# A change to a kernel

A Trainium2 kernel in Tile for eight cores. Each change is traced through the code before it is run; then its result is given, and at the end why.

## The inputs

From the reference program:

~~~python
kernel_name = 'mk_xattn_ffn_d1_seqx_r4_3f722a'
~~~

The reference program's inputs, by name, type and shape, before any split over the cores:

~~~text
x: bfloat16 [4, 512, 256]
ctx_1024: bfloat16 [4, 512, 256]
L0_xattn_igate_kernel: bfloat16 [768, 8]
L0_xattn_igate_bias: bfloat16 [8]
L0_xattn_fgate_kernel: bfloat16 [768, 8]
L0_xattn_fgate_bias: bfloat16 [8]
L0_ffn_w_router: bfloat16 [256, 32]
L0_ffn_w_gate: bfloat16 [32, 256, 256]
L0_ffn_w_up: bfloat16 [32, 256, 256]
L0_ffn_w_down: bfloat16 [32, 256, 256]
~~~

## The kernel

This version passes the check below.

~~~python
import ml_dtypes
import numpy as np
from concourse import mybir
import concourse.bass as bass
from concourse.replica_groups import get_cc_xor_peer_info
dt = mybir.dt
AF = mybir.ActivationFunctionType
OP = mybir.AluOpType
AX = mybir.AxisListType
F32, BF, U32, F16 = dt.float32, dt.bfloat16, dt.uint32, dt.float16
GROUPS = [list(range(8))]
ALL = ("core_a", "core_b", "hbm")
NEG = -1.0e30
SQE = float(np.sqrt(32.0e-6))
LQS = float(np.log(1.0 / 32.0 ** 0.5))
def _const_a():
    j, i = np.arange(128)[:, None], np.arange(128)[None, :]
    c = np.zeros((128, 400), np.float32)
    c[:, 0:128] = j == i
    c[:, 128:256] = -(j <= i).astype(np.float32)
    c[:, 256:384] = np.where(j <= i, 0.0, -30000.0)
    for h in range(8):
        c[[64 + h, 96 + h], 384 + h] = 1.0
        c[[64 + h, 96 + h], 392 + h] = -1.0
    return c.astype(ml_dtypes.bfloat16)
def _const_b():
    blk = np.zeros((128, 8, 64), np.float32)
    e = np.zeros((128, 2, 4, 32), np.float32)
    for h in range(8):
        blk[[h, 32 + h], h] = 1.0
        blk[[64 + h, 96 + h], h] = -1.0
        e[[64 + h, 96 + h], h % 2, h // 2] = 1.0
    return np.concatenate([blk.reshape(128, 512), e.reshape(128, 256), -e.reshape(128, 256)], 1).astype(ml_dtypes.bfloat16)
def _const_c():
    j, i = np.arange(128)[:, None], np.arange(128)[None, :]
    u = (j < i).astype(np.float32)
    ui = (j <= i).astype(np.float32)
    e = np.arange(32)
    row = lambda v: np.broadcast_to(np.asarray(v, np.float32).reshape(1, -1), (128, np.size(v)))
    tab = np.where(e % 4 < 2, (e >> 2) * 160 + (e & 1) * 80, 1280 + (e & 1) * 640 + (e >> 2) * 80) - 1920
    reset = np.tile([0.0] + [1.0] * 7, 4)
    before = (np.arange(3)[None, :] < (np.arange(8) // 2)[:, None]).astype(np.float32)
    return np.concatenate([u - 1, ui - 1, u, ui, u, u, row(e), row(tab), row(np.arange(4) * 80 + 1), row(reset), row(before)], 1).astype(ml_dtypes.bfloat16)
def input_shard_spec():
    return {
        "x": (("core_a", "core_b"), None, None),
        "ctx_1024": (("core_a", "core_b"), None, None),
        "L0_ffn_w_gate": (ALL, None, None),
        "L0_ffn_w_up": (ALL, None, None),
        "L0_ffn_w_down": (ALL, None, None),
    }
def kernel(tc, ins, outs):
    nc = tc.nc
    V, S, T, P = nc.vector, nc.scalar, nc.tensor, nc.gpsimd
    x, ctx = ins["x"], ins["ctx_1024"]
    out = outs[0]
    pid = nc.partition_id()
    own = bass.ds(pid % 2, 1)
    with (
        tc.sbuf_pool(name="sb", bufs=1) as sb,
        tc.psum_pool(name="ps", bufs=2) as ps,
        tc.tile_pool(name="dr", bufs=1, space=bass.MemoryType.DRAM) as dr,
    ):
        def t(shape, dtype, name):
            return sb.tile(shape, dtype, name=name)
        def pt(shape, dtype, name, tag):
            return ps.tile(shape, dtype, name=name, tag=tag)
        dc = nc.inline_tensor(_const_c(), name="const_c")
        da = nc.inline_tensor(_const_a(), name="const_a")
        db = nc.inline_tensor(_const_b(), name="const_b")
        xin = t([128, 4, 256], BF, "xin")
        xsrc = x[0].rearrange("(n p) d -> p n d", p=128)
        nc.sync.dma_start(out=xin[:, 0:2], in_=xsrc[:, 0:2])
        nc.scalar.dma_start(out=xin[:, 2:4], in_=xsrc[:, 2:4])
        cin = t([128, 4, 256], BF, "cin")
        nc.sync.dma_start(out=cin[:], in_=ctx[0].rearrange("(n p) d -> p n d", p=128))
        S.preload_act_table_set("natural_log_exp_and_others")
        ca = t([128, 400], BF, "ca")
        nc.sync.dma_start(out=ca[:], in_=da[:, :])
        wi = t([128, 6, 8], BF, "wi")
        nc.sync.dma_start(out=wi[:], in_=ins["L0_xattn_igate_kernel"].rearrange("(k p) h -> p k h", p=128))
        wf = t([128, 6, 8], BF, "wf")
        nc.scalar.dma_start(out=wf[:], in_=ins["L0_xattn_fgate_kernel"].rearrange("(k p) h -> p k h", p=128))
        bias = t([1, 2, 8], BF, "bias")
        nc.sync.dma_start(out=bias[:, 0, :], in_=ins["L0_xattn_igate_bias"][None, :])
        nc.scalar.dma_start(out=bias[:, 1, :], in_=ins["L0_xattn_fgate_bias"][None, :])
        cb = t([128, 1024], BF, "cb")
        nc.sync.dma_start(out=cb[:], in_=db[:, :])
        RB = t([128, 4, 512], BF, "RB")
        nc.sync.dma_start(out=RB[0:64], in_=db[0:64, 0:512].unsqueeze(1).broadcast_to([64, 4, 512]))
        xo = t([128, 2, 256], BF, "xo")
        nc.sync.dma_start(out=xo[:], in_=x[0].rearrange("(a p c) d -> p a c d", a=2, c=2)[:, :, own, :].rearrange("p a c d -> p (a c) d"))
        wr = t([128, 2, 33], BF, "wr")
        P.memset(wr[:, :, 32:33], 1.0)
        nc.sync.dma_start(out=wr[:, :, 0:32], in_=ins["L0_ffn_w_router"].rearrange("(k p) e -> p k e", p=128))
        NC = 6 * 128 + 32 + 32 + 4 + 32 + 24
        cc_ = t([128, NC], BF, "cc_")
        nc.sync.dma_start(out=cc_[:], in_=dc[:, :])
        wg = t([128, 4, 2, 256], BF, "wg")
        nc.sync.dma_start(out=wg[:], in_=ins["L0_ffn_w_gate"].rearrange("e (k p) f -> p e k f", p=128))
        wu = t([128, 4, 2, 256], BF, "wu")
        nc.sync.dma_start(out=wu[:], in_=ins["L0_ffn_w_up"].rearrange("e (k p) f -> p e k f", p=128))
        wd = t([128, 4, 2, 256], BF, "wd")
        nc.sync.dma_start(out=wd[:], in_=ins["L0_ffn_w_down"].rearrange("e (k p) f -> p e k f", p=128))
        dz0 = nc.inline_tensor(np.zeros((128, 512), ml_dtypes.bfloat16), name="const_z")
        fall = [t([128, 4, 2, 256], BF, f"fall{a}") for a in range(2)]
        for a in range(2):
            nc.sync.dma_start(out=fall[a][:].rearrange("p b c f -> p b (c f)"), in_=dz0[:, :].unsqueeze(1).broadcast_to([128, 4, 512]))
        idb, nub, maskf, sel, nsel = ca[:, 0:128], ca[:, 128:256], ca[:, 256:384], ca[:, 384:392], ca[:, 392:400]
        blk = cb[:, 0:512]
        ehp = cb[:, 512:768].rearrange("p (r c) -> p r c", r=2)
        ehn = cb[:, 768:1024].rearrange("p (r c) -> p r c", r=2)
        onesb = t([128, 128], BF, "onesb")
        V.memset(onesb[:], 1.0)
        negb = t([128, 128], BF, "negb")
        V.memset(negb[:], -1.0)
        c_eps5 = t([128, 1], F32, "c_eps5")
        V.memset(c_eps5[:], 1e-5)
        c_eps6 = t([128, 1], F32, "c_eps6")
        V.memset(c_eps6[:], 1e-6)
        c_d = t([128, 1], F32, "c_d")
        V.memset(c_d[:], SQE * 1e-6)
        c_q = t([128, 1], F32, "c_q")
        V.memset(c_q[:], LQS)
        alh = t([128, 2, 4, 128], BF, "alh")
        V.memset(alh[:], 0.0)
        qbd = t([128, 4, 4, 2, 64], BF, "qbd")
        P.memset(qbd[:], 0.0)
        zf = t([128, 128], F32, "zf")
        P.memset(zf[:], 0.0)
        asp = t([128, 512], BF, "asp")
        P.memset(asp[64:128, :], 1.0)
        mS = t([128, 4, 33], BF, "mS")
        V.memset(mS[:], 0.0)
        for g in range(4):
            V.memset(mS[32 * g:32 * g + 32, g, :], 1.0)
        va = t([128, 4, 8, 33], BF, "va")
        P.memset(va[:, :, :, 32:33], 1.0)
        P.tensor_copy(va[:, :, :, 0:32], cin[:].rearrange("p n (h d) -> p n h d", h=8))
        W = t([128, 6, 2, 8], BF, "W")
        P.tensor_copy(W[:, :, 0, :].rearrange("p k (g r) -> p k g r", g=4), wi[:].rearrange("p k (r g) -> p k g r", g=4))
        P.tensor_copy(W[:, :, 1, :].rearrange("p k (g r) -> p k g r", g=4), wf[:].rearrange("p k (r g) -> p k g r", g=4))
        bp = t([1, 2, 8], BF, "bp")
        P.tensor_copy(bp[:].rearrange("p a (g r) -> p a g r", g=4), bias[:].rearrange("p a (r g) -> p a g r", g=4))
        tab_e = cc_[:, 768:800]
        tab_row = cc_[:, 800:832]
        tab4 = cc_[:, 832:836]
        reset = cc_[:, 836:868]
        before = cc_[:, 868:892].rearrange("p (k b) -> p k b", k=8)
        ub1, ui1 = cc_[:, 0:128], cc_[:, 128:256]
        stack = cc_[:, 256:768].rearrange("p (s c i) -> p s c i", s=2, c=2)
        msch = tc.manual_schedule(engines={mybir.EngineType.PE, mybir.EngineType.Activation, mybir.EngineType.DVE})
        msch.__enter__()
        st = t([128, 4, 6], F32, "st")
        mv = t([128, 4, 2], F32, "mv")
        rs = t([128, 4], F32, "rs")
        qn = t([128, 4, 256], BF, "qn")
        for f in range(2):
            n2 = slice(2 * f, 2 * f + 2)
            for n in (2 * f, 2 * f + 1):
                V.bn_stats(st[:, n, :], xin[:, n, :])
            for n in (2 * f, 2 * f + 1):
                V.bn_aggr(mv[:, n, :], st[:, n, :])
            S.activation(rs[:, n2], mv[:, n2, 1], AF.Ln, bias=c_eps5[:])
            S.activation(rs[:, n2], rs[:, n2], AF.Exp, scale=-0.5)
        for n in range(4):
            V.tensor_scalar(qn[:, n, :], xin[:, n, :], mv[:, n, 0:1], rs[:, n:n + 1], OP.subtract, OP.mult)
        kT = t([128, 2, 512], BF, "kT")
        for d in range(2):
            tp = pt([128, 512], BF, f"tc{d}", "w")
            for n in range(4):
                T.transpose(tp[:, n * 128:n * 128 + 128], cin[:, n, d * 128:d * 128 + 128], idb)
            S.copy(kT[:, d, :], tp[:])
        qT = t([128, 2, 512], BF, "qT")
        tq = [pt([128, 512], BF, f"tq{d}", "sc") for d in range(2)]
        for n in range(4):
            for d in range(2):
                T.transpose(tq[d][:, n * 128:n * 128 + 128], qn[:, n, d * 128:d * 128 + 128], idb)
        V.tensor_copy(qT[:, 0, :], tq[0][:])
        S.copy(qT[:, 1, :], tq[1][:])
        AT = pt([64, 512], F32, "AT", "s")
        GN = pt([128, 80], F32, "GN", "s")
        G = GN[:, 0:64].rearrange("p (n a h) -> p n a h", n=4, a=2)
        NL = GN[:, 64:80].rearrange("p (a h) -> p a h", a=2)
        T.matmul(GN[:, 0:64].rearrange("p (n c) -> p n c", n=4), lhsT=onesb[0:1, :], rhs=bp[:].rearrange("p a h -> p (a h)").unsqueeze(1).broadcast_to([1, 4, 16]), start=True, stop=False, skip_group_check=True)
        for n in range(4):
            g = GN[:, 16 * n:16 * n + 16]
            js = slice(n * 128, n * 128 + 128)
            for k in range(2):
                T.matmul(g, lhsT=kT[:, k, js], rhs=W[:, 2 + k].rearrange("p a h -> p (a h)"), start=False, stop=False, skip_group_check=True)
                T.matmul(g, lhsT=kT[:, k, js], rhs=W[:, 4 + k].rearrange("p a h -> p (a h)"), start=False, stop=False, skip_group_check=True)
        for k in range(2):
            for n in range(4):
                T.matmul(GN[:, 16 * n:16 * n + 16], lhsT=qT[:, k, n * 128:n * 128 + 128], rhs=W[:, k].rearrange("p a h -> p (a h)"), start=False, stop=(k == 1), skip_group_check=True)
        L = [None] * 4
        def mask_mm(n):
            L[n] = pt([128, 512], F32, f"L{n}", "w")
            T.matmul(L[n][:].rearrange("p (k i) -> p k i", k=8), lhsT=idb, rhs=mask[:].unsqueeze(1).broadcast_to([128, 8, 64]), start=True, stop=False)
        nuo = t([128, 64], BF, "nuo")
        P.tensor_copy(nuo[:], ca[:, 128:256].rearrange("p (q c) -> p q c", c=2)[:, :, own].rearrange("p q c -> p (q c)"))
        mask = t([128, 64], BF, "mask")
        P.tensor_copy(mask[:], ca[:, 256:384].rearrange("p (q c) -> p q c", c=2)[:, :, own].rearrange("p q c -> p (q c)"))
        qo = t([128, 2, 4, 64], BF, "qo")
        qv = qT[:].rearrange("p r (n q c) -> p r n q c", n=4, c=2)
        for g in range(4):
            gs = slice(32 * g, 32 * g + 32)
            (V if g < 2 else P).tensor_copy(qbd[gs, :, g, :, :], qv[gs, :, :, :, own].rearrange("p r n q c -> p n r (q c)"))
        P.tensor_copy(qo[:], qv[:, :, :, :, own].rearrange("p r n q c -> p r n (q c)"))
        Sc = [None] * 4
        def warm(o, k):
            w = o.shape[-1]
            for _ in range(k):
                T.matmul(o, lhsT=idb, rhs=kT[:, 0, 0:w], start=True, stop=True)
        Sc[0] = pt([128, 4, 2, 64], F32, "Sc0", "sc")
        wtile = Sc[0][:].rearrange("p g r i -> p (g r i)")
        mask_mm(0)
        mask_mm(1)
        az = t([128, 4, 8], F32, "az")
        S.activation(az[:], G[:, :, 1, :], AF.Abs)
        S.activation(az[:], az[:], AF.Exp, scale=-1.0)
        S.activation(az[:], az[:], AF.Ln, bias=1.0)
        lf = t([128, 4, 8], F32, "lf")
        V.scalar_tensor_tensor(lf[:], G[:, :, 1, :], 0.0, az[:], OP.min, OP.subtract)
        lfs = t([128, 2, 4, 8], BF, "lfs")
        V.tensor_copy(lfs[:, 0], lf[:])
        V.tensor_tensor(lfs[:, 1], lf[:], lfs[:, 0], OP.subtract)
        for s in range(2):
            T.matmul(G[:, :, 0, :], lhsT=nub, rhs=lfs[:, s], start=False, stop=False, skip_group_check=True)
            for J in range(3):
                T.matmul(G[:, J + 1:4, 0, :], lhsT=negb[:], rhs=lfs[:, s, J, :].unsqueeze(1).broadcast_to([128, 3 - J, 8]), start=False, stop=(s == 1), skip_group_check=True)
        warm(wtile, 1)
        lp = t([128, 2, 8], F32, "lp")
        P.tensor_tensor(lp[:, 0], lf[:, 0], lf[:, 1], OP.add)
        P.tensor_tensor(lp[:, 1], lp[:, 0], lf[:, 2], OP.add)
        lps = t([128, 2, 4, 8], BF, "lps")
        P.tensor_copy(lps[:, 0, 1, :], lf[:, 0])
        P.tensor_copy(lps[:, 0, 2:4, :], lp[:])
        P.tensor_tensor(lps[:, 1, 1, :], lf[:, 0], lps[:, 0, 1, :], OP.subtract)
        P.tensor_tensor(lps[:, 1, 2:4, :], lp[:], lps[:, 0, 2:4, :], OP.subtract)
        nws = t([128, 32], F32, "nws")
        ig = G[:, :, 0, :]
        al4 = alh[:].rearrange("p s n (q h) -> p s n q h", q=4)
        V.tensor_copy(al4[:, 0, :, 2:4, 0:8], ig.unsqueeze(2).broadcast_to([128, 4, 2, 8]))
        S.copy(al4[:, 0, :, 0, 0:8], ig)
        V.tensor_tensor(al4[:, 1, :, 1:4, 0:8], ig.unsqueeze(2).broadcast_to([128, 4, 3, 8]), al4[:, 0, :, 2:3, 0:8].broadcast_to([128, 4, 3, 8]), OP.subtract)
        AFt = pt([128, 512], F32, "AFt", "u")
        for s in range(2):
            for n in range(4):
                T.matmul(AFt[64:128, n * 128:n * 128 + 128], lhsT=alh[:, s, n, 64:128], rhs=idb, start=(s == 0 and n == 0), stop=(s == 1), skip_group_check=True)
        for s in range(2):
            for n in range(4):
                T.matmul(AT[:, n * 128:n * 128 + 128], lhsT=alh[:, s, n, 0:64], rhs=idb, start=(s == 0 and n == 0), stop=(s == 1), skip_group_check=True)
        def sc_mm(n):
            if Sc[n] is None:
                Sc[n] = pt([128, 4, 2, 64], F32, f"Sc{n}", "sc")
            for r in range(2):
                T.matmul(Sc[n][:, :, r, :], lhsT=kT[:, r, n * 128:n * 128 + 128], rhs=qbd[:, n, :, r, :], start=True, stop=True)
        WS = pt([128, 32], F32, "WS", "u")
        for d in range(2):
            T.matmul(WS[:], lhsT=negb[:], rhs=wr[:, d, 0:32], start=(d == 0), stop=(d == 1))
        sc_mm(0)
        sc_mm(1)
        ml = t([128, 512], F32, "ml")
        mlo = ml[:].rearrange("p (n q c) -> p n q c", n=4, c=2)[:, :, :, own].rearrange("p n q c -> p n (q c)")
        mle = ml[:].rearrange("p (n i) -> p n i", n=4)[:, 0:3, 127]
        Ms = t([128, 4, 64], BF, "Ms")
        Rs = t([128, 3], BF, "Rs")
        D = [t([128, 512], BF, f"D{n}") for n in range(4)]
        C = [t([128, 4, 2, 64], BF, f"C{n}") for n in range(4)]
        def scan(n):
            js = slice(n * 128, n * 128 + 128)
            ini = NEG if n == 0 else ml[64:128, n * 128 - 1:n * 128]
            V.tensor_tensor_scan(ml[64:128, js], zf[64:128, :], AFt[64:128, js], ini, OP.add, OP.max)
        def mhi(n):
            S.copy(Ms[64:128, n], mlo[64:128, n])
        def mlw(n):
            V.tensor_tensor(Ms[96:128, n], mlo[96:128, n], Ms[96:128, n], OP.subtract)
        def rbm(n):
            (P if n == 3 else V).tensor_tensor(RB[64:128, n, :].rearrange("p (k i) -> p k i", k=8), blk[64:128, :].rearrange("p (k i) -> p k i", k=8), Ms[64:128, n, :].unsqueeze(1).broadcast_to([64, 8, 64]), OP.mult)
        def rbl(n):
            if L[n] is None:
                mask_mm(n)
            T.matmul(L[n][:], lhsT=asp[:, n * 128:n * 128 + 128], rhs=RB[:, n, :], start=False, stop=True)
        def dexp(n):
            S.activation(D[n][:], L[n][:], AF.Exp, bias=c_q[:])
        def cmul(n):
            V.tensor_tensor(C[n][:].rearrange("p g r i -> p (g r i)"), Sc[n][:].rearrange("p g r i -> p (g r i)"), D[n][:], OP.mult)
        U = [pt([128, 264], F32, "U0", "u"), None]
        warm(U[0][:], 3)
        OFF = [0, 192, 320]
        eq = t([128, 2, 384], BF, "eq")
        qt = t([128, 2, 384], BF, "qt")
        Sb = t([128, 2, 3, 132], BF, "Sb")
        ke = t([128, 3, 256], BF, "ke")
        ee = t([128, 3, 8], BF, "ee")
        en = t([128, 2, 8], F32, "en")
        def diag(n):
            po = slice((n % 2) * 64, (n % 2) * 64 + 64)
            for h in range(8):
                T.matmul(U[n // 2][po, h * 33:h * 33 + 33], lhsT=C[n][:, h % 4, h // 4, :], rhs=va[:, n, h, :], start=(n == 0 and h == 0), stop=True, skip_group_check=True)
        def inter(n):
            po = slice((n % 2) * 64, (n % 2) * 64 + 64)
            for J in range(n):
                c0 = OFF[J] + 64 * (n - 1 - J)
                for r in range(2):
                    T.matmul(U[n // 2][po, r * 132:r * 132 + 132], lhsT=qt[:, r, c0:c0 + 64], rhs=Sb[:, r, J, :], start=(J == 0 and r == 0), stop=False, skip_group_check=True)
        def kexp(J):
            (V if J < 2 else P).tensor_tensor(
                ke[:, J].rearrange("p (r g d) -> p r g d", r=2, g=4),
                cin[:, J].rearrange("p (r g d) -> p r g d", r=2, g=4),
                ee[:, J].rearrange("p (g r) -> p r g", g=4).unsqueeze(3).broadcast_to([128, 2, 4, 32]), OP.mult)
        def eqexp(r):
            EQ = pt([128, 384], F32, f"EQ{r}", "s")
            for J in range(3):
                w = 64 * (3 - J)
                o = EQ[:, OFF[J]:OFF[J] + w]
                T.matmul(o, lhsT=ehn[64:128, r, :], rhs=Ms[64:128, J + 1:4, :].rearrange("p n i -> p (n i)"), start=True, stop=False)
                T.matmul(o, lhsT=ehp[64:128, r, :], rhs=Rs[64:128, J:J + 1].broadcast_to([64, w]), start=False, stop=True)
            S.activation(eq[:, r, :], EQ[:], AF.Exp, bias=c_q[:])
        def qscale(J):
            w = 64 * (3 - J)
            (V if J == 0 else P).tensor_tensor(qt[:, :, OFF[J]:OFF[J] + w], qo[:, :, J + 1:4, :].rearrange("p r n i -> p r (n i)"), eq[:, :, OFF[J]:OFF[J] + w], OP.mult)
        A = [None, None]
        def state(r):
            A[r] = pt([128, 3, 132], F32, f"A{r}", "s" if r else "u")
            for J in range(3):
                T.matmul(A[r][:, J, :], lhsT=ke[:, J, r * 128:r * 128 + 128], rhs=va[:, J, r * 4:r * 4 + 4, :].rearrange("p h d -> p (h d)"), start=True, stop=True)
        def smask(r):
            V.tensor_tensor(Sb[:, r], A[r][:], mS[:].rearrange("p g d -> p (g d)").unsqueeze(1).broadcast_to([128, 3, 132]), OP.mult)
        scan(0)
        mhi(0)
        scan(1)
        S.copy(asp[0:64, :], AT[0:64, :])
        mhi(1)
        S.activation(nws[:], WS[:], AF.Copy, scale=1.0 / 256)
        mlw(0)
        scan(2)
        mhi(2)
        rbm(0)
        rbl(0)
        dexp(0)
        V.tensor_copy(Rs[64:128, :], mle[64:128])
        mlw(1)
        V.tensor_tensor(Rs[96:128, :], mle[96:128], Rs[96:128, :], OP.subtract)
        scan(3)
        mhi(3)
        rbm(1)
        rbl(1)
        mlw(2)
        for J in range(3):
            T.matmul(G[:, J, 0, :], lhsT=Rs[64:128, J:J + 1].broadcast_to([64, 128]), rhs=nsel[64:128, :], start=False, stop=True, skip_group_check=True)
        S.activation(ee[:], G[:, 0:3, 0, :], AF.Exp)
        rbm(2)
        mlw(3)
        dexp(1)
        eqexp(0)
        cmul(0)
        kexp(0)
        kexp(1)
        kexp(2)
        for m in range(2):
            o = NL[m * 64:m * 64 + 64]
            for s in range(2):
                T.matmul(o, lhsT=nuo[:], rhs=lfs[:, s, m::2, :], start=False, stop=False, skip_group_check=True)
            for s in range(2):
                if m == 0:
                    T.matmul(o[:, 1, :], lhsT=negb[:, 0:64], rhs=lps[:, s, 2, :], start=False, stop=False, skip_group_check=True)
                else:
                    T.matmul(o, lhsT=negb[:, 0:64], rhs=lps[:, s, 1::2, :], start=False, stop=False, skip_group_check=True)
        for n in range(4):
            T.matmul(NL[(n % 2) * 64:(n % 2) * 64 + 64, n // 2, :], lhsT=Ms[64:128, n, :], rhs=nsel[64:128, :], start=False, stop=True, skip_group_check=True)
        S.activation(en[:], NL, AF.Exp)
        rbl(2)
        dexp(2)
        rbm(3)
        cmul(1)
        state(0)
        state(1)
        eqexp(1)
        rbl(3)
        dexp(3)
        sc_mm(2)
        diag(0)
        smask(0)
        smask(1)
        qscale(0)
        qscale(1)
        qscale(2)
        cmul(2)
        sc_mm(3)
        U[1] = pt([128, 264], F32, "U1", "u")
        inter(1)
        diag(1)
        inter(2)
        diag(2)
        io320 = t([128, 320], F16, "io320")
        P.iota(io320[:], pattern=[[1, 320]], base=1, channel_multiplier=0, allow_small_or_imprecise_dtypes=True)
        io4 = t([128, 4], BF, "io4")
        P.tensor_copy(io4[:], tab_e[:, bass.ds(pid * 4, 4)])
        bsel = t([128, 3], F32, "bsel")
        P.tensor_copy(bsel[:], before[:, bass.ds(pid, 1), :].rearrange("p k b -> p (k b)"))
        io8 = t([80, 8], F32, "io8")
        P.iota(io8[:], pattern=[[80, 8]], base=1, channel_multiplier=1, allow_small_or_imprecise_dtypes=True)
        wb = t([128, 3, 128], BF, "wb")
        for b in range(3):
            P.tensor_scalar(wb[:, b, :], onesb[:], bsel[:, b:b + 1], None, OP.mult)
        mC = t([128, 2, 128], BF, "mC")
        for k in range(2):
            P.tensor_copy(mC[:, k, :], stack[:, k, bass.ds(pid % 2, 1), :].rearrange("p c i -> p (c i)"))
        xt = t([128, 2, 256], BF, "xt")
        base = t([128, 2, 256], F32, "base")
        rt = t([128, 2], BF, "rt")
        gate = t([128, 2], F32, "gate")
        xall = [t([128, 8, 256], BF, f"xall{a}") for a in range(2)]
        rall = t([128, 4, 2, 2], BF, "rall")
        x1 = t([128, 2, 256], F32, "x1")
        xm = t([128, 2, 256], F32, "xm")
        den = t([128, 2, 8], F32, "den")
        ssq = t([128, 2, 8], F32, "ssq")
        fac = t([128, 2, 8], F32, "fac")
        mv2 = t([128, 2, 2], F32, "mv2")
        r2 = t([128, 2], F32, "r2")
        i8 = t([128, 2, 8], U32, "i8")
        m8 = t([128, 2, 8], F32, "m8")
        lgs = [None, None]
        def denom(r):
            u = U[r][:].rearrange("p (k g d) -> p k g d", k=2, g=4)[:, :, :, 32]
            d = den[:, r, :].rearrange("p (k g) -> p k g", k=2)
            V.scalar_tensor_tensor(d, u, -1.0, en[:, r, :].rearrange("p (g k) -> p k g", g=4), OP.mult, OP.max)
            V.scalar_tensor_tensor(d, d, 1e18, u, OP.min, OP.max)
            S.activation(den[:, r, :], den[:, r, :], AF.Square, scale=SQE, bias=c_d[:])
        sq = t([128, 2, 8, 32], F32, "sq")
        def square(r):
            S.activation(sq[:, r], U[r][:].rearrange("p (h d) -> p h d", h=8)[:, :, 0:32], AF.Square)
        cmul(3)
        inter(3)
        diag(3)
        msch.__exit__(None, None, None)
        msch = tc.manual_schedule(engines={mybir.EngineType.PE, mybir.EngineType.Activation, mybir.EngineType.DVE, mybir.EngineType.Pool})
        msch.__enter__()
        OHf = t([128, 4, 4, 32], BF, "OHf")
        F1 = t([128, 3, 2, 32], BF, "F1")
        F2 = t([128, 3, 32], BF, "F2")
        OHo = t([128, 2, 2, 32], BF, "OHo")
        rf = rall[:].rearrange("p b c a -> p (b c a)")
        with tc.collective(replica_groups=GROUPS, shared_outs=[xall[0][:], xall[1][:], rall[:]], sems=3) as cc:
            square(0)
            denom(0)
            V.tensor_reduce(ssq[:, 0, :], sq[:, 0], AX.X, OP.add)
            square(1)
            denom(1)
            V.tensor_reduce(ssq[:, 1, :], sq[:, 1], AX.X, OP.add)
            V.tensor_tensor(fac[:], ssq[:], den[:], OP.add)
            S.activation(fac[:], fac[:], AF.Ln, scale=1.0 / 32)
            S.activation(fac[:], fac[:], AF.Exp, scale=-0.5)
            for r in range(2):
                V.tensor_tensor(xm[:, r, :].rearrange("p (h d) -> p h d", h=8), U[r][:].rearrange("p (h d) -> p h d", h=8)[:, :, 0:32], fac[:, r, :].unsqueeze(2).broadcast_to([128, 8, 32]), OP.mult)
            x1b = t([128, 2, 256], BF, "x1b")
            tps = [pt([128, 2, 128], BF, f"tx{r}", "w") for r in range(2)]
            xT = t([128, 2, 2, 128], BF, "xT")
            for r in range(2):
                V.tensor_tensor(x1b[:, r, :], xm[:, r, :], xo[:, r, :], OP.add)
                for d in range(2):
                    T.transpose(tps[r][:, d, :], x1b[:, r, d * 128:d * 128 + 128], idb)
            for r in range(2):
                P.tensor_tensor(x1[:, r, :], xm[:, r, :], xo[:, r, :], OP.add)
            st2 = t([128, 2, 6], F32, "st2")
            for r in range(2):
                V.bn_stats(st2[:, r, :], x1[:, r, :])
            for r in range(2):
                V.bn_aggr(mv2[:, r, :], st2[:, r, :])
            lc = t([128, 2, 32], F32, "lc")
            for r in range(2):
                S.copy(xT[:, r], tps[r][:])
                lgs[r] = pt([128, 33], F32, f"lg{r}", "s")
                for d in range(2):
                    T.matmul(lgs[r][:], lhsT=xT[:, r, d, :], rhs=wr[:, d, :], start=(d == 0), stop=(d == 1))
            S.activation(r2[:], mv2[:, :, 1], AF.Ln, bias=c_eps5[:])
            S.activation(r2[:], r2[:], AF.Exp, scale=-0.5)
            for r in range(2):
                V.scalar_tensor_tensor(lc[:, r, :], nws[:], lgs[r][:, 32:33], lgs[r][:, 0:32], OP.mult, OP.add)
            for r in range(2):
                V.max(m8[:, r, :], lc[:, r, :])
            for r in range(2):
                V.max_index(i8[:, r, :], m8[:, r, :], lc[:, r, :])
            V.tensor_copy(rt[:], i8[:, :, 0])
            for r in range(2):
                V.tensor_scalar(xt[:, r, :], x1[:, r, :], mv2[:, r, 0:1], r2[:, r:r + 1], OP.subtract, OP.mult)
            ir = cc.remote_dma_broadcast_einops(rall[:].rearrange("p b c a -> p (b c) a"), rt[:], remote_sem=cc.sems[1], repeat="R p a -> S p R a")
            i0 = cc.remote_dma_broadcast_einops(xall[0][:], xt[:, 0, :], remote_sem=cc.sems[0], repeat="R p f -> S p R f")
            cc.wait_inc(cc.sems[1], ir, acquire=[rall[:]])
            i1 = cc.remote_dma_broadcast_einops(xall[1][:], xt[:, 1, :], remote_sem=cc.sems[2], repeat="R p f -> S p R f")
            P.tensor_tensor(OHf[:].rearrange("p b s e -> p (b s) e"), rf.unsqueeze(2).broadcast_to([128, 16, 32]), tab_e.unsqueeze(1).broadcast_to([128, 16, 32]), OP.subtract)
            nm = t([128, 2], F32, "nm")
            V.scalar_tensor_tensor(nm[:], m8[:, :, 0], -1.0, r2[:], OP.mult, OP.mult)
            pe = t([128, 2, 32], F32, "pe")
            sm = t([128, 2], F32, "sm")
            for r in range(2):
                S.activation(pe[:, r, :], lc[:, r, :], AF.Exp, scale=r2[:, r:r + 1], bias=nm[:, r:r + 1], accum_out=sm[:, r:r + 1])
            wt2 = pt([128, 512], F32, "wt2", "sc")
            dz = t([128, 2], F32, "dz")
            S.activation(dz[:], sm[:], AF.Silu)
            warm(wt2[:, 0:256], 11)
            cc.wait_inc(cc.sems[0], i0, acquire=[xall[0][:]])
            P.tensor_scalar(OHf[:], OHf[:], 0.0, None, OP.is_equal)
            cc.wait_inc(cc.sems[2], i1, acquire=[xall[1][:]])
        OH = t([128, 16, 4], BF, "OH")
        V.tensor_tensor(OH[:], rf.unsqueeze(2).broadcast_to([128, 16, 4]), io4[:].unsqueeze(1).broadcast_to([128, 16, 4]), OP.is_equal)
        ov5 = OH[:].rearrange("p (b c a) e -> p b c a e", b=4, c=2)
        E1 = t([128, 4, 4, 2], BF, "E1")
        V.tensor_tensor(E1[:].rearrange("p e b a -> p b a e"), ov5[:, :, 0], ov5[:, :, 1], OP.add)
        E2 = t([128, 32], BF, "E2")
        V.tensor_tensor_scan(E2[:], reset, E1[:].rearrange("p e b a -> p (e b a)"), 0.0, OP.mult, OP.add)
        PO = pt([128, 16, 4], F32, "PO", "w")
        po5 = PO[:].rearrange("p (b c a) e -> p b c a e", b=4, c=2)
        T.matmul(PO[:].rearrange("p s e -> p (s e)"), lhsT=ub1, rhs=OH[:].rearrange("p s e -> p (s e)"), start=True, stop=False, skip_group_check=True)
        T.matmul(po5[:, :, 0], lhsT=ub1, rhs=ov5[:, :, 1], start=False, stop=False, skip_group_check=True)
        T.matmul(po5[:, :, 1], lhsT=ui1, rhs=ov5[:, :, 0], start=False, stop=False, skip_group_check=True)
        for c in range(2):
            T.matmul(po5[:, :, c], lhsT=onesb[:], rhs=E2[:].rearrange("p (e b a) -> p b a e", e=4, b=4), start=False, stop=True, skip_group_check=True)
        se = t([128, 16, 4], F32, "se")
        V.scalar_tensor_tensor(se[:].rearrange("p s e -> p (s e)"), PO[:].rearrange("p s e -> p (s e)"), 80.0, OH[:].rearrange("p s e -> p (s e)"), OP.is_lt, OP.mult)
        pe4 = t([128, 16, 4], F32, "pe4")
        V.tensor_tensor(pe4[:], PO[:], tab4.unsqueeze(1).broadcast_to([128, 16, 4]), OP.add)
        V.tensor_tensor(pe4[:], pe4[:], se[:], OP.mult)
        cl = t([128, 16], F32, "cl")
        V.tensor_reduce(cl[:], pe4[:], AX.X, OP.add)
        ncl = t([128, 16], F32, "ncl")
        V.tensor_scalar(ncl[:], cl[:], -1.0, None, OP.mult)
        warm(wt2[:, 0:256], 7)
        sl = t([128, 16, 320], BF, "sl")
        sab = t([128, 3, 320], F16, "sab")
        for a in range(2):
            for R in range(8):
                k = a * 8 + R
                j = 2 * R + a
                if k in (4, 9, 15):
                    q = (4, 9, 15).index(k)
                    S.activation(sab[:, q, :], io320[:], AF.Abs, bias=ncl[:, j:j + 1])
                    S.activation(sl[:, k, :], sab[:, q, :], AF.Relu, scale=-1.0, bias=1.0)
                elif k == 12:
                    P.tensor_scalar(sl[:, k, :], io320[:], cl[:, j:j + 1], None, OP.is_equal)
                else:
                    V.tensor_scalar(sl[:, k, :], io320[:], cl[:, j:j + 1], None, OP.is_equal)
        P.tensor_tensor(F1[:], OHf[:, 0:3, 0:2, :], OHf[:, 0:3, 2:4, :], OP.add)
        P.tensor_tensor(F2[:], F1[:, :, 0, :], F1[:, :, 1, :], OP.add)
        P.tensor_copy(OHo[:].rearrange("p c a e -> p (c a) e"), OHf[:, bass.ds(pid // 2, 1), :, :].rearrange("p b s e -> p (b s) e"))
        P.tensor_tensor(base[:], x1[:], xt[:], OP.add)
        XP = {}
        X = t([128, 2, 320], BF, "X")
        act = t([128, 2, 4, 80], BF, "act")
        y = t([80, 4, 256], BF, "y")
        def evac(e):
            V.tensor_copy(X[:, :, e * 80:e * 80 + 80], XP[e][2][:])
        def gather(e0, ne, ks, ev=True):
            es = slice(e0 * 80, (e0 + ne) * 80)
            if e0 not in XP:
                if ne == 2:
                    XP[e0] = [pt([128, 160], F32, f"XP0{d}", ("sc", "u")[d])[:] for d in range(2)]
                else:
                    xp = pt([128, 2, 80], F32, f"XP{e0}", "sc")
                    XP[e0] = [xp[:, d, :] for d in range(2)]
                    XP[e0].append(xp)
            for k in ks:
                for d in range(2):
                    T.matmul(XP[e0][d], lhsT=xall[k // 8][:, k % 8, d * 128:d * 128 + 128], rhs=sl[:, k, es], start=(k == 0 and (d == 0 or ne == 2)), stop=(k == 15), skip_group_check=True)
            if ks[-1] == 15 and ev:
                if ne == 2:
                    S.copy(X[:, 0, es], XP[e0][0])
                    V.tensor_copy(X[:, 1, es], XP[e0][1])
                else:
                    V.tensor_copy(X[:, :, es], XP[e0][2][:])
        def up(e):
            es = slice(e * 80, e * 80 + 80)
            gu = [pt([128, 2, 80], F32, f"gu{e}{i}", "ws"[i]) for i in range(2)]
            for o, w in zip(gu, (wg, wu)):
                for f in range(2):
                    for d in range(2):
                        T.matmul(o[:, f, :], lhsT=w[:, e, d, f * 128:f * 128 + 128], rhs=X[:, d, es], start=(d == 0), stop=(d == 1))
            si = t([128, 2, 80], F32, f"si{e}")
            S.activation(si[:], gu[0][:], AF.Silu)
            V.tensor_tensor(act[:, :, e, :], si[:], gu[1][:], OP.mult)
        def down(e):
            yp = pt([80, 256], F32, f"yp{e}", "u")
            for f in range(2):
                T.matmul(yp[:], lhsT=act[:, f, e, :], rhs=wd[:, e, f, :], start=(f == 0), stop=(f == 1))
            (S.copy if e % 2 == 0 else V.tensor_copy)(y[:, e, :], yp[:])
        rv = t([128, 2], F32, "rv")
        rvs = t([128, 2, 2], BF, "rvs")
        gi = t([128, 2], U32, "gi")
        ge = t([128, 2], F32, "ge")
        gee = t([128, 2], F32, "gee")
        sw = t([128, 2, 32], F32, "sw")
        pw = t([128, 2, 32], F32, "pw")
        rv16 = t([80, 256], F16, "rv16")
        sh = t([80, 8, 256], BF, "sh")
        def owner_pos():
            V.reciprocal(gate[:], sm[:])
            PW = pt([128, 2, 32], F32, "PW", "u")
            for k in range(2):
                T.matmul(PW[:].rearrange("p a e -> p (a e)"), lhsT=mC[:, k, :], rhs=OHo[:, k].rearrange("p a e -> p (a e)"), start=(k == 0), stop=False, skip_group_check=True)
                T.matmul(PW[:, 1, :], lhsT=onesb[:], rhs=OHo[:, k, 0, :], start=False, stop=False, skip_group_check=True)
            for b in range(3):
                T.matmul(PW[:], lhsT=wb[:, b, :], rhs=F2[:, b, :].unsqueeze(1).broadcast_to([128, 2, 32]), start=False, stop=(b == 2), skip_group_check=True)
            return PW
        def owner_lim(PW):
            V.scalar_tensor_tensor(sw[:].rearrange("p a e -> p (a e)"), PW[:].rearrange("p a e -> p (a e)"), 80.0, OHo[:, bass.ds(pid % 2, 1)].rearrange("p c a e -> p (c a e)"), OP.is_lt, OP.mult)
            V.scalar_tensor_tensor(pw[:], PW[:], 1.0, tab_row.unsqueeze(1).broadcast_to([128, 2, 32]), OP.add, OP.add)
        def owner_mask():
            V.tensor_tensor(pw[:], pw[:], sw[:], OP.mult)
            V.tensor_reduce(ge[:], sw[:], AX.X, OP.add)
        def owner_row():
            V.tensor_reduce(rv[:], pw[:], AX.X, OP.add)
            V.tensor_tensor(ge[:], ge[:], gate[:], OP.mult)
        def owner_idx():
            V.tensor_scalar(gi[:], rv[:], 0.0, 1919.0, OP.min, OP.add)
            V.tensor_copy(rvs[:, 0, :], rv[:])
            V.scalar_tensor_tensor(gee[:], rv[:], 0.0, ge[:], OP.is_le, OP.mult)
            V.tensor_tensor(rvs[:, 1, :], rv[:], rvs[:, 0, :], OP.subtract)
        def onehot(lo, hi):
            for R in range(lo, hi):
                V.tensor_scalar(sh[:, R, :], rv16[:], io8[:, R:R + 1], None, OP.is_equal)
        def owner_bc():
            RV = pt([80, 256], F32, "RV", "w")
            for a in range(2):
                for q in range(2):
                    T.matmul(RV[:, a * 128:a * 128 + 128], lhsT=rvs[:, q, a:a + 1].broadcast_to([128, 80]), rhs=idb, start=(q == 0), stop=(q == 1))
            return RV
        yd = dr.tile([24, 80, 256], BF, name="yd")
        ydo = [yd[0:16].rearrange("(r e) p f -> r e p f", e=2), yd[16:24].rearrange("(r e) p f -> r e p f", e=1)]
        y3 = t([80, 8, 256], BF, "y3")
        with tc.collective(replica_groups=GROUPS, shared_outs=[yd[:], y3[:]], sems=3) as cc:
            js = []
            def send(e0, ne):
                js.append(cc.remote_dma_broadcast_einops(ydo[e0 // 2].rearrange("r e p f -> p r e f"), y[:, e0:e0 + ne, :], remote_sem=cc.sems[len(js)], repeat="R p e f -> S p R e f"))
            gather(0, 2, range(15))
            PW = owner_pos()
            gather(0, 2, range(15, 16))
            owner_lim(PW)
            gather(2, 1, range(6))
            owner_mask()
            up(0)
            owner_row()
            up(1)
            gather(2, 1, range(6, 16), False)
            down(0)
            owner_idx()
            evac(2)
            down(1)
            send(0, 2)
            up(2)
            gather(3, 1, range(11), False)
            down(2)
            gather(3, 1, range(11, 16), False)
            evac(3)
            send(2, 1)
            RV = owner_bc()
            up(3)
            S.copy(rv16[:], RV[:])
            onehot(0, 3)
            cc.wait_inc(cc.sems[0], js[0], acquire=[yd[0:16]])
            cc.wait_inc(cc.sems[1], js[1], acquire=[yd[16:24]])
            yg = t([128, 2, 256], BF, "yg")
            ydf = yd[:].rearrange("r p f -> (r p) f")
            for a in range(2):
                P.indirect_dma_start(out=yg[:, a, :], out_offset=None, in_=ydf, in_offset=bass.IndirectOffsetOnAxis(ap=gi[:, a:a + 1], axis=0))
            down(3)
            onehot(3, 8)
            i3 = cc.remote_dma_broadcast_einops(y3[:], y[:, 3, :], remote_sem=cc.sems[2], repeat="R p f -> S p R f")
            wt3 = pt([128, 512], F32, "wt3", "sc")
            warm(wt3[:, 0:256], 11)
            cc.wait_inc(cc.sems[2], i3, acquire=[y3[:]])
        fin = t([128, 2, 256], BF, "fin")
        ov = out.rearrange("b (a p c) d -> a p b (c d)", a=2, c=2)
        with tc.collective(replica_groups=GROUPS, shared_outs=[fall[0][:], fall[1][:]], sems=2) as cc:
            FP = [pt([128, 256], F32, f"FP{a}", "u") for a in range(2)]
            for a in range(2):
                for R in range(8):
                    T.matmul(FP[a][:], lhsT=sh[:, R, a * 128:a * 128 + 128], rhs=y3[:, R, :], start=(R == 0), stop=(R == 7))
            for a in range(2):
                V.scalar_tensor_tensor(base[:, a, :], yg[:, a, :], gee[:, a:a + 1], base[:, a, :], OP.mult, OP.add)
                V.scalar_tensor_tensor(fin[:, a, :], FP[a][:], ge[:, a:a + 1], base[:, a, :], OP.mult, OP.add)
            for arm in tc.SwitchCoreId([mybir.EngineType.Pool], n=256):
                rank = arm.logical % 8
                first = arm.logical - rank
                peers = [get_cc_xor_peer_info(first + r, r, node_id_4=arm.node_id_4) for r in range(8)]
                incs = sum(bin(p.peer_dma_mask).count("1") for p in peers)
                for a in range(2):
                    cc.remote_dma(fall[a][:, rank // 2, rank % 2, :], fin[:, a, :], remote_sem=cc.sems[a], pid=peers[rank].peer_pid, routing_id=peers[rank].peer_routing_id, dma_engine_mask=peers[rank].peer_dma_mask)
                if rank == 0:
                    cc.wait_inc(cc.sems[0], incs, acquire=[fall[0][:]])
            nc.sync.dma_start(out=ov[0], in_=fall[0][:].rearrange("p b c f -> p b (c f)"))
            for arm in tc.SwitchCoreId([mybir.EngineType.Pool], n=256):
                if arm.logical % 8 == 0:
                    cc.wait_inc(cc.sems[1], incs, acquire=[fall[1][:]])
            nc.scalar.dma_start(out=ov[1], in_=fall[1][:].rearrange("p b c f -> p b (c f)"))
        msch.__exit__(None, None, None)
~~~

## The check

Each version is built for the chip and then run in the instruction-level simulator with its race detector on. The run must end, and the outputs must be finite and agree with the reference within bounds. A version can fail by a data race, a semaphore race, a deadlock, NaN or inf, wrong values, a read of memory that it has not written, or a refusal by the build. The simulator fills memory that was never written with NaN and refuses most reads of bytes that still belong to an earlier tile. Tile gives a tile its slot at its first write; tiles of one tag take their slots in the order in which the code first writes them, while other ready work may be reordered; a deadlock over slots is found when the kernel is built.

## Change 1, to the kernel above

~~~diff
--- before.py
+++ after.py
@@ -86,8 +86,6 @@
         nc.scalar.dma_start(out=bias[:, 1, :], in_=ins["L0_xattn_fgate_bias"][None, :])
         cb = t([128, 1024], BF, "cb")
         nc.sync.dma_start(out=cb[:], in_=db[:, :])
-        RB = t([128, 4, 512], BF, "RB")
-        nc.sync.dma_start(out=RB[0:64], in_=db[0:64, 0:512].unsqueeze(1).broadcast_to([64, 4, 512]))
         xo = t([128, 2, 256], BF, "xo")
         nc.sync.dma_start(out=xo[:], in_=x[0].rearrange("(a p c) d -> p a c d", a=2, c=2)[:, :, own, :].rearrange("p a c d -> p (a c) d"))
         wr = t([128, 2, 33], BF, "wr")
@@ -128,8 +126,7 @@
         P.memset(qbd[:], 0.0)
         zf = t([128, 128], F32, "zf")
         P.memset(zf[:], 0.0)
-        asp = t([128, 512], BF, "asp")
-        P.memset(asp[64:128, :], 1.0)
+        asp = t([64, 512], BF, "asp")
         mS = t([128, 4, 33], BF, "mS")
         V.memset(mS[:], 0.0)
         for g in range(4):
@@ -275,12 +272,13 @@
             S.copy(Ms[64:128, n], mlo[64:128, n])
         def mlw(n):
             V.tensor_tensor(Ms[96:128, n], mlo[96:128, n], Ms[96:128, n], OP.subtract)
-        def rbm(n):
-            (P if n == 3 else V).tensor_tensor(RB[64:128, n, :].rearrange("p (k i) -> p k i", k=8), blk[64:128, :].rearrange("p (k i) -> p k i", k=8), Ms[64:128, n, :].unsqueeze(1).broadcast_to([64, 8, 64]), OP.mult)
-        def rbl(n):
+        def rba(n):
             if L[n] is None:
                 mask_mm(n)
-            T.matmul(L[n][:], lhsT=asp[:, n * 128:n * 128 + 128], rhs=RB[:, n, :], start=False, stop=True)
+            T.matmul(L[n][:], lhsT=asp[0:64, n * 128:n * 128 + 128], rhs=blk[0:64], start=False, stop=False, skip_group_check=True)
+        def rbl(n):
+            for h in range(8):
+                T.matmul(L[n][:, h * 64:h * 64 + 64], lhsT=nsel[64:128, h:h + 1].broadcast_to([64, 128]), rhs=Ms[64:128, n, :], start=False, stop=(h == 7), skip_group_check=True)
         def dexp(n):
             S.activation(D[n][:], L[n][:], AF.Exp, bias=c_q[:])
         def cmul(n):
@@ -305,7 +303,7 @@
                 for r in range(2):
                     T.matmul(U[n // 2][po, r * 132:r * 132 + 132], lhsT=qt[:, r, c0:c0 + 64], rhs=Sb[:, r, J, :], start=(J == 0 and r == 0), stop=False, skip_group_check=True)
         def kexp(J):
-            (V if J < 2 else P).tensor_tensor(
+            (V if J < 1 else P).tensor_tensor(
                 ke[:, J].rearrange("p (r g d) -> p r g d", r=2, g=4),
                 cin[:, J].rearrange("p (r g d) -> p r g d", r=2, g=4),
                 ee[:, J].rearrange("p (g r) -> p r g", g=4).unsqueeze(3).broadcast_to([128, 2, 4, 32]), OP.mult)
@@ -330,27 +328,26 @@
         scan(0)
         mhi(0)
         scan(1)
-        S.copy(asp[0:64, :], AT[0:64, :])
+        S.copy(asp[:], AT[:])
         mhi(1)
         S.activation(nws[:], WS[:], AF.Copy, scale=1.0 / 256)
         mlw(0)
         scan(2)
         mhi(2)
-        rbm(0)
+        rba(0)
         rbl(0)
+        rba(1)
         dexp(0)
         V.tensor_copy(Rs[64:128, :], mle[64:128])
         mlw(1)
         V.tensor_tensor(Rs[96:128, :], mle[96:128], Rs[96:128, :], OP.subtract)
         scan(3)
         mhi(3)
-        rbm(1)
         rbl(1)
         mlw(2)
         for J in range(3):
             T.matmul(G[:, J, 0, :], lhsT=Rs[64:128, J:J + 1].broadcast_to([64, 128]), rhs=nsel[64:128, :], start=False, stop=True, skip_group_check=True)
         S.activation(ee[:], G[:, 0:3, 0, :], AF.Exp)
-        rbm(2)
         mlw(3)
         dexp(1)
         eqexp(0)
@@ -370,13 +367,14 @@
         for n in range(4):
             T.matmul(NL[(n % 2) * 64:(n % 2) * 64 + 64, n // 2, :], lhsT=Ms[64:128, n, :], rhs=nsel[64:128, :], start=False, stop=True, skip_group_check=True)
         S.activation(en[:], NL, AF.Exp)
+        rba(2)
         rbl(2)
         dexp(2)
-        rbm(3)
         cmul(1)
         state(0)
         state(1)
         eqexp(1)
+        rba(3)
         rbl(3)
         dexp(3)
         sc_mm(2)
~~~

### Trace

1. Diff, hunk by hunk.
 - Hunk 1 removes the tile `RB` and its DMA from `db[0:64, 0:512]`.
 - Hunk 2 shrinks `asp` from `[128, 512]` to `[64, 512]` and drops the Pool memset of rows 64..127.
 - Hunk 3 removes `rbm`, adds `rba(n)` (one matmul, K = 64 on partitions 0..63, 512 columns of `L[n]`), and turns `rbl(n)` into eight matmuls with K = 64 on partitions 64..127, 64 columns each.
 - Hunk 4 moves `kexp(1)` to Pool.
 - Hunk 5 copies all of `AT` into `asp`, drops the early `rbm` calls and adds `rba(0)`, `rba(1)`.
 - Hunk 6 adds `rba(2)`, `rba(3)` and drops `rbm(3)`.

2. Removed names. Are `RB`, `rbm` or rows 64..127 of `asp` still read? `RB` was read only by the old `rbl` and written by `rbm`; both are gone. `asp` is now read only by `asp[0:64, n * 128:n * 128 + 128]`, 64 rows, all written by `S.copy(asp[:], AT[:])`, with `AT` declared `[64, 512]`. Shapes agree and no unwritten row is read.

3. Is the arithmetic the same? Formerly, row p of 64..127 of the stationary was 1 and the moving operand was `blk[p,k] * Ms[p,i]`. In `_const_b`, `blk[[64 + h, 96 + h], h] = -1.0`, so head h received -(Ms[64+h] + Ms[96+h]). Now the stationary is `nsel[64:128, h:h + 1]` broadcast to 128 columns. `_const_a` puts -1 at rows 64+h and 96+h in column 392+h, and `nsel` is `ca[:, 392:400]`. Head 0 goes to columns 0..63, head 3 to 192..255, head 7 to 448..511, matching `(k i)` with k = 8. The other half, `asp` against `blk[0:64]`, equals the old rows 0..63 of `RB`. Values agree.

4. Are the `Ms` rows finite where the mask is zero? `alh` is memset to 0, so rows 72..95 and 104..127 of `AFt` are transposes of zeros, and the scan over 64..127 is finite. `mhi` writes all of `Ms[64:128, n]`. Zero times finite is safe.

5. Order of `Ms` against its readers. `rbl(0)` follows `mlw(0)`; `rbl(1)` follows `mlw(1)`; `rbl(2)` and `rbl(3)` follow `mlw(2)` and `mlw(3)`. Tile records read-after-write on `Ms`. These reads see both halves.

6. Slots of tag "w", two of them. `L[0]` and `L[1]` are first written by `mask_mm(0)` and `mask_mm(1)`. `L[2]` is first written inside `rba(2)`, which stands after `dexp(0)`; `L[3]` inside `rba(3)`, after `dexp(1)`. Each slot's last reader precedes its next owner, so no cycle over slots is formed.

7. Accumulation bits. `mask_mm` has `start=True` over the full 512 columns, a 2 KiB bank; `rba` and the eight `rbl` matmuls have `start=False`, so they add. `stop=(h == 7)` has no effect on data: the PSUM page says `last_mm` behaves as 0. The group opened by `mask_mm` without `skip_group_check` is now followed by matmuls that skip the check, with a stop only over columns 448..511; how the group check treats that is not on the printed lines, so nothing rests on it.

8. Row tiles of the added matmuls. Which array rows do neighbours on TensorE use, and which bank do they write?
 - `mask_mm(0)`: `lhsT=idb`, K = 128, all row groups, bank of `L[0]`.
 - `rba(0)`: `lhsT=asp[0:64, 0:128]`, rows 0..63, bank of `L[0]`, columns 0..511, all 128 partitions.
 - `rbl(0)`, h = 0: `lhsT=nsel[64:128, 0:1]`, rows 64..127, bank of `L[0]`, columns 0..63; h = 3, columns 192..255; h = 7, columns 448..511.
 The row position follows from the operand's start partition: 0 for `rba`, 64 for `rbl`. These are disjoint row tiles.

9. Can the two run at once? The Trainium skill's page "TensorE: Matmul & The Clock Gate" states that matmuls placed in distinct row groups run concurrently, with starts about 4 ns apart. `rba(0)` streams 512 columns, some 213 ns warm. `rbl(0)` stands directly behind it.
 Does a wait separate them? `rbl(0)` needs `Ms[:, 0]` from `mlw(0)`, a DVE instruction that depends on `mhi(0)`, not on `rba(0)`. `rba(0)` needs the `asp` copy, which ACT issues after `mhi(0)`. Nothing makes `rbl(0)` wait for the completion of `rba(0)`; only queue order on TensorE stands between them.

10. Is queue order enough? The Trainium skill's page "PSUM — Partial Sum Buffer" says different row tiles cannot access the same PSUM bank at the same time, that software must synchronise them, and that two TensorE writes from different row tiles of one tiling mode into one bank × quadrant raise the collision error. Tile gives two TensorE instructions queue order only, which does not cover row tiles. The pair `rba(0)`, `rbl(0)` writes one bank, in all four quadrants, and columns 0..511 contain every `rbl` slice.

11. Do the other trips repeat it? `rba(1)` precedes `rbl(1)`, which waits on `mlw(1)`, still not on `rba(1)`. `rba(2)` is immediately followed by `rbl(2)`, whose `Ms[:, 2]` was ready long before, so no wait delays it. `rba(3)` and `rbl(3)` likewise, with `mlw(3)` far behind. Pairs n = 2 and n = 3 overlap on any schedule, since PE order is manual here. Between `rbl(0)` and `rba(1)` the banks differ, so that pair is harmless.

12. Does older code already mix disjoint row tiles in one bank back to back? `eqexp` uses rows 64..127 for both operands. In `GN`, the bias matmul with `onesb[0:1]` is followed by K = 128 matmuls, whose rows include row 0; the `Rs` and `Ms` matmuls with rows 64..127 come after K = 128 ones. In each neighbouring pair the row groups overlap. The former `rbl`, with ones in rows 64..127 of `asp`, also kept K = 128. The disjoint pair is new.

13. `kexp(1)` on Pool: `ke`, `cin`, `ee` are all SBUF, so Pool may read them; `state(0)` reads `ke[:, 1]` under a Tile dependency. Legal, only slower.

14. Weighing. Values, coverage, slots and operand legality hold. The fault is the unsynchronised pair of row tiles writing one PSUM bank, first met at `rba(0)` then `rbl(0)` and certain to be adjacent at n = 2 and n = 3. The forecast is that the race check reports a PSUM bank conflict between these TensorE writes; the remaining doubt is whether the detector models row tiles.

Verdict before the run: it fails with a data race (chance of passing: 32 in 100).

### Result

The version failed with a data race.

~~~text
concourse.bass_interp.WorkerRaceCondition: Worker process crashed during simulation: 1 (exit code 1), 2 (exit code 1), 3 (exit code 1), 4 (exit code 1), 5 (exit code 1), 6 (exit code 1), 7 (exit code 1), 8 (exit code 1)
Worker 1 raised bass_rust.PsumBankConflict: PSUM bank conflict (core 0): PE WRITE(L0_262) and the earlier PE WRITE(L0_262) both use PSUM bank 0, partitions 0-31, and nothing orders them: the earlier instruction is PE instruction #156 and engine PE is only synchronized with PE instructions through #140. PSUM collision: two Tensor Engine matmuls from different row tiles (stationary operands at SBUF partitions 0 and 64, tiling mode 64x128) write the same PSUM bank quadrant (partitions 0-127 and 0-127) without ordering. The PE array runs different row tiles of one tiling mode concurrently; on trn2 [cut]
Prior Instruction I-351 :  PE Matmult wait:S[DMAHW0_88]>=32 out=[dt.float32@L0_262_set:[[512, 128], [1, 512]]] in=[dt.bfloat16@cb_124_set:[[1024, 64], [1, 512]], dt.bfloat16@asp_161_set:[[512, 64], [1, 128]]] start_tensor_calc=False stop_tensor_calc=False tile_size=(64, 128) tile_position=(0, 0) ldweights=False  layer=timed_kernel
Current Instruction I-352 :  PE Matmult wait:S[DVE_88]>=35 out=[dt.float32@L0_262_set:[[512, 128], [1, 64]]] in=[dt.bfloat16@Ms_322_set+16384:[[256, 64], [1, 64]], dt.bfloat16@ca_115_set+25992:[[400, 64], [0, 128]]] start_tensor_calc=False stop_tensor_calc=False tile_size=(64, 128) tile_position=(64, 0) ldweights=False  layer=timed_kernel
Prior Instruction Traceback:
File "kernel.py", line 337, in kernel
rba(0)
File "kernel.py", line 278, in rba
T.matmul(L[n][:], lhsT=asp[0:64, n * 128:n * 128 + 128], rhs=blk[0:64], start=False, stop=False, skip_group_check=True)
~~~

## Trying a fix

Steps 8 to 10 found it: prior I-351 is `rba(0)` at `tile_position=(0, 0)`, current I-352 is `rbl(0)` at `(64, 0)`, both on `L0`, PSUM bank 0. Zeros in `asp` rows 64..127 let every `rba(n)` take K = 128, leaving no disjoint pair.

~~~diff
--- before.py
+++ after.py
@@ -127,5 +127,6 @@
         zf = t([128, 128], F32, "zf")
         P.memset(zf[:], 0.0)
-        asp = t([64, 512], BF, "asp")
+        asp = t([128, 512], BF, "asp")
+        P.memset(asp[64:128, :], 0.0)
         mS = t([128, 4, 33], BF, "mS")
         V.memset(mS[:], 0.0)
@@ -276,5 +277,5 @@
             if L[n] is None:
                 mask_mm(n)
-            T.matmul(L[n][:], lhsT=asp[0:64, n * 128:n * 128 + 128], rhs=blk[0:64], start=False, stop=False, skip_group_check=True)
+            T.matmul(L[n][:], lhsT=asp[:, n * 128:n * 128 + 128], rhs=blk, start=False, stop=False, skip_group_check=True)
         def rbl(n):
             for h in range(8):
@@ -329,5 +330,5 @@
         mhi(0)
         scan(1)
-        S.copy(asp[:], AT[:])
+        S.copy(asp[0:64, :], AT[:])
         mhi(1)
         S.activation(nws[:], WS[:], AF.Copy, scale=1.0 / 256)
~~~

`rba` now uses all array rows, so it overlaps the rows of `rbl` and has another tiling mode, as in the passing `GN` sequence. The added rows give zero times a finite `blk` value. No other 64-row pair in a bank starts at different rows. The remaining risk is the group that `mask_mm` opens: its only stop covers columns 448..511, and `dexp` reads all 512. That doubt is moderate. Chance of passing: 82 in 100.

The patched version stopped with an error in the simulator.

~~~text
concourse.bass_interp.WorkerFailure: Worker process crashed during simulation: 1 (exit code 1), 2 (exit code 1), 3 (exit code 1), 4 (exit code 1), 5 (exit code 1), 6 (exit code 1), 7 (exit code 1), 8 (exit code 1)
Worker 1 raised RuntimeError: Attempt to read from psum tensor L0_263 but that data is in the middle of an accumulation group.
(The other workers' errors are in this exception's `raised`, and on stderr.)
~~~

### A second try, on top of the first

The first fault is gone: no bank conflict is reported, and the simulator now refuses a read it never reached before. `L0_263` matches `L[0]`, whose first reader is `dexp(0)`. `mask_mm(0)` opens an accumulation group over all 512 columns without `skip_group_check`. In `rbl(0)` only h = 7 has `stop=True`, over columns 448..511, and it skips the group check. The former `rbl` closed the group with one unskipped matmul over the 512 columns. A repair can supply that closing matmul. The `asp` product already has the full width and K = 128, so it goes last in `rbl`, after the eight slices. The same slip holds for `L[1]`, `L[2]` and `L[3]`; the shared helper mends all four.

~~~diff
--- before.py
+++ after.py
@@ -274,11 +274,10 @@
         def mlw(n):
             V.tensor_tensor(Ms[96:128, n], mlo[96:128, n], Ms[96:128, n], OP.subtract)
-        def rba(n):
+        def rbl(n):
             if L[n] is None:
                 mask_mm(n)
-            T.matmul(L[n][:], lhsT=asp[:, n * 128:n * 128 + 128], rhs=blk, start=False, stop=False, skip_group_check=True)
-        def rbl(n):
             for h in range(8):
-                T.matmul(L[n][:, h * 64:h * 64 + 64], lhsT=nsel[64:128, h:h + 1].broadcast_to([64, 128]), rhs=Ms[64:128, n, :], start=False, stop=(h == 7), skip_group_check=True)
+                T.matmul(L[n][:, h * 64:h * 64 + 64], lhsT=nsel[64:128, h:h + 1].broadcast_to([64, 128]), rhs=Ms[64:128, n, :], start=False, stop=False, skip_group_check=True)
+            T.matmul(L[n][:], lhsT=asp[:, n * 128:n * 128 + 128], rhs=blk, start=False, stop=True)
         def dexp(n):
             S.activation(D[n][:], L[n][:], AF.Exp, bias=c_q[:])
@@ -336,7 +335,5 @@
         scan(2)
         mhi(2)
-        rba(0)
         rbl(0)
-        rba(1)
         dexp(0)
         V.tensor_copy(Rs[64:128, :], mle[64:128])
@@ -369,5 +366,4 @@
             T.matmul(NL[(n % 2) * 64:(n % 2) * 64 + 64, n // 2, :], lhsT=Ms[64:128, n, :], rhs=nsel[64:128, :], start=False, stop=True, skip_group_check=True)
         S.activation(en[:], NL, AF.Exp)
-        rba(2)
         rbl(2)
         dexp(2)
@@ -376,5 +372,4 @@
         state(1)
         eqexp(1)
-        rba(3)
         rbl(3)
         dexp(3)
~~~

Opening and closing matmuls now cover the same 512 columns and both keep the group check, as in the passing kernel. The eight slices between them neither start nor stop a group. The sum has the same terms in another order. K = 128 after K = 64 in one bank already occurs in `GN`. `asp` and `Ms` are written before `rbl(0)` in code order, so no wait cycle arises. A small risk is a later fault still hidden. Chance of passing: 88 in 100.

The patched version passed the check.

The run confirms the last version; on a chip it was not run. The last version removes the row-tile collision and meets the simulator's rule on accumulation groups, and it keeps the removal of `RB` and the eight slices. It gives up the 64-row `asp` product and `rba(1)`'s place ahead of `dexp(0)`. No run separates the closing matmul's full width from its missing `skip_group_check`, nor tests the new order alone. The printed code shows no other place to mend.

## Why change 1 failed

Two matmuls from different row tiles of one tiling mode may not write one PSUM bank × quadrant unless software orders them; the PSUM page says so. Before the change, one K = 128 matmul per `L[n]`, with all 128 rows of `asp` and `RB`, kept such a pair from arising.

The collision stopped the simulation before a second fault could show. The simulator refuses to read PSUM data in the middle of an accumulation group opened without `skip_group_check`, so the group that `mask_mm` opens that way over 512 columns has to be closed before `dexp` reads them. The former `rbl` did that with one unskipped, full-width `stop=True`. A single skipped stop on h = 7 did not.

The first hazard is one of the chip: the PSUM page measured such pairs as error 1004 at four or more fp32 columns per matmul, and these write 512 and 64. The second is the simulator's rule: by the same page `last_mm` has no observable effect on hardware. This kernel on a chip: not run.

The trace in hindsight. The forecast was right, by the right cause; steps 8 to 10 decided it, and the run settles the doubt in step 14 whether "the detector models row tiles". Step 6 holds. Step 11's "overlap on any schedule" for n = 2 and n = 3 was not run; the message names n = 0 only. Step 7 is right that `stop` has no effect on data, but its "nothing rests on it" fell short: the build accepted the group, and the simulator then refused the read once the collision was gone. The patched version closes each group with one unskipped matmul over 512 columns and passes.

To carry over. When matmuls use different row tiles of one tiling mode, as on partitions 0..63 and 64..127 here, check whether two of them write the same PSUM bank × quadrant with nothing but TensorE queue order between them: queue order does not separate such row tiles, whether or not the matmuls accumulate. When a matmul is split, check also, for the simulator, that the split still closes the accumulation group over all columns that are read.
